# A change to a kernel

A Trainium2 kernel in raw Bass. Each change is traced through the code before it is run; then its result is given, and at the end why.

## The inputs

The reference program's inputs, by name, type and shape:

~~~text
L0_attn_x: float32 [1, 2048, 512]
L0_attn_w_qkv: float32 [512, 1536]
L0_attn_w_out: float32 [512, 512]
L0_attn_q_gain: float32 [16]
L0_ffn_gate_w: float32 [512, 8]
L0_ffn_w_gate: float32 [8, 512, 352]
L0_ffn_w_up: float32 [8, 512, 352]
L0_ffn_w_down: float32 [8, 352, 512]
L0_ffn_sw_gate: float32 [512, 704]
L0_ffn_sw_up: float32 [512, 704]
L0_ffn_sw_down: float32 [704, 512]
~~~

## The kernel

This version passes the check below. Parts that the changes do not touch are left out, as marked.

~~~python
from contextlib import ExitStack
import numpy as np
import concourse.bass as bass
import concourse.mybir as mybir
F32 = mybir.dt.float32
F32R = mybir.dt.float32r
BF16 = mybir.dt.bfloat16
I32 = mybir.dt.int32
U32 = mybir.dt.uint32
ALU = mybir.AluOpType
ACT = mybir.ActivationFunctionType
AX = mybir.AxisListType.X
P = 128
T, D = 2048, 512
NT, KC = T // P, D // P
HEADS, HD = 16, 32
HG = 4
NG = HEADS // HG
CH = 512
NC, TPC = T // CH, CH // P
E, TOPK, FH, FS = 8, 2, 352, 704
MAX_TILES = TOPK * T // P + E - 1
UNIT_EPS, LN_EPS = 1e-6, 1e-5
MASKED = -1.0e30
RSQRT_GUESS = float(0x5F3759DF)
EXP_SAFE = 80.0
STEP_AT = [0, 4, 12, 24, 40]
SLOTS = STEP_AT[-1]
PROJECT_AT = {(2, 0): 0, (2, 1): 1, (2, 2): 3, (2, 3): 4,
# ... lines 30 to 48 stand in the diff
    return min(n for n in range(STEP_AT[i], STEP_AT[i + 1]) if n not in DIRECT)
def work_at(table, slot, g):
    for (c, part), at in table.items():
        if isinstance(g, int) and g == 0 and c in (1, 2) and at < 4 and table is not NORMALISE_AT:
            at = LATE_AT.get((table is TURN_AT, c, part), at)
        ahead = c < 2 and slot >= STEP_AT[3]
        if at == slot and (not isinstance(g, int) or g + ahead < NG):
            yield g + ahead, c, part
def step_of(slot):
    i = max(n for n in range(NC) if STEP_AT[n] <= slot)
    return i, slot - STEP_AT[i]
def build(nc, x, w_qkv, w_out, q_gain, gate_w, w_gate, w_up, w_down, sw_gate, sw_up, sw_down,
          rope_cos, rope_sin, numbers, out):
    with ExitStack() as ctx:
        def sem(name):
            return ctx.enter_context(nc.semaphore(name))
        BASE = -(-nc.sbuf_base // 32) * 32
        TOP = 229344
        def at(name, offset, shape, dt):
            size = int(np.prod(shape[1:])) * (2 if dt == BF16 else 4)
            assert BASE + offset + size <= TOP, (name, offset, size)
            return nc.alloc_sbuf_tensor_at(name, shape, dt, offset=BASE + offset)
        xT_h = at("xT_h", 0, [P, KC, T], F32R)
        xT_l = at("xT_l", 32768, [P, KC, T], F32R)
        k_stack = at("k_stack", 65536, [P, HG, T], F32R)
        q_stack = at("q_stack", 98304, [P, 2, HG, CH], F32R)
        v_sb = at("v_sb", 114688, [P, NT, P], F32)
        wqkv_h = at("wqkv_h", 122880, [P, KC, 3 * P], F32R)
        wqkv_l = at("wqkv_l", 129024, [P, KC, 3 * P], F32R)
        probs = at("probs", 135168, [P, 4, HG, CH], F32)
        x_in = at("x_in", 135168, [P, 4, D], F32)
        key_sum = at("key_sum", 167936, [P, HG, CH], F32)
        qk = at("qk", 176128, [P, 2, TPC, HG, HD], F32)
# ... lines 82 to 88 stand in the diff
        sin = at("sin", 204800, [P, NC, TPC, HD // 2], F32)
        ident = at("ident", 208896, [P, P], F32)
        ident_r = at("ident_r", 206848, [P, P], F32R)
        ident_b = at("ident_b", 209408, [P, P], BF16)
        mask_b = at("mask_b", 209664, [P, P], BF16)
        ones = at("ones", 209920, [P, HD], F32)
# ... lines 95 to 97 left out
        sq_sum = at("sq_sum", 210208, [P, 2, TPC, HG], F32)
        inv_norm = at("inv_norm", 210464, [P, 2, TPC, HG], F32)
        newton = at("newton", 210592, [P, 2, TPC, HG], F32)
        shift_now = at("shift_now", 212128, [P, 2], F32)
        inv_col = at("inv_col", 210720, [P, CH // 32], F32)
        scores = ctx.enter_context(nc.psum_tensor("scores", [P, 2, 2, CH], F32))
# ... lines 104 to 109 stand in the diff
        x_loaded = [sem(f"x_loaded{n}") for n in range(4)]
        x_turned, xT_high, xT_low = sem("x_turned"), sem("xT_high"), sem("xT_low")
        w_loaded, w_high, w_low = sem("w_loaded"), sem("w_high"), sem("w_low")
        qkv_done, qkv_copied = sem("qkv_done"), sem("qkv_copied")
# ... lines 114 to 121 stand in the diff
        y_copied, y_ready = sem("y_copied"), sem("y_ready")
        y_stored = [sem(f"y_stored{n}") for n in range(2)]
        x1T_h = at("x1T_h", 0, [P, KC, T], F32R)
        x1T_l = at("x1T_l", 32768, [P, KC, T], F32R)
        x1 = at("x1", 65536, [P, NT, D], F32)
        x_res = at("x_res", 193536, [P, 4, D], F32)
        rows = at("rows", 106496, [P, 4, D], F32)
        y_raw = at("y_raw", 114688, [P, 4, NG, P], F32)
        wo_l = at("wo_l", 122880, [P, NG, D], F32R)
# ... lines 131 to 138 left out
        GATE, UP, DOWN = 0, 2 * KC * FH, 4 * KC * FH
# ... lines 140 to 145 left out
        stage = at("stage", 201728, [P, 2, D], F32)
# ... lines 147 to 155 left out
        before = at("before", R0 + 4096, [P, 2, NT, E], F32)
# ... lines 157 to 163 left out
        tiles_of = at("tiles_of", 206240, [P, E], F32)
# ... lines 165 to 232 left out
        RAW_AT = [0, KC * FH, 2 * KC * FH]
# ... lines 234 to 253 left out
        def load_y(sp, t):
            sp.dma_start(y_of(t), y_dram[:, :, t * P:(t + 1) * P].rearrange("g p t -> p g t")).then_inc(y_loaded[t % 4], 16)
            sp.dma_start(x_of(t), x_rows[t * P:(t + 1) * P, :]).then_inc(y_loaded[t % 4], 16)
        def load_piece(sp, lot, piece):
# ... lines 258 to 261 left out
            src, to = weights_of(lot)[piece], raw[:, RAW_AT[piece]:]
            if piece < 2:
                sp.dma_start(to[:, 0:KC * FH].rearrange("p (k n) -> p k n", k=KC), src.rearrange("(k p) n -> p k n", p=P)).then_inc(ffn_loaded[piece], 16)
            else:
                sp.dma_start(to[:, 0:2 * D].rearrange("p (k n) -> p k n", k=2), src[0:2 * P].rearrange("(k p) n -> p k n", p=P)).then_inc(ffn_loaded[piece], 16)
                sp.dma_start(to[0:FH - 2 * P, 2 * D:3 * D], src[2 * P:FH]).then_inc(ffn_loaded[piece], 16)
        def tail_sync(sp):
            sp.wait_ge(pv_done, SLOTS * NG)
            for n in range(2):
                sp.wait_ge(y_stored[n], 16 * NC * NG // 2)
            for t in range(TPC, NT):
# ... lines 273 to 277 left out
                if t == 2 * TPC - 1:
                    sp.wait_ge(sums_done, len(ADDING) * NG)
# ... lines 280 to 283 left out
            def store_half(t):
                sp.wait_ge(down_read, t + 1)
                sp.dma_start(half_dram[t * P:(t + 1) * P, :], stage[:, t % 2]).then_inc(half_stored[t % 2], 16)
# ... lines 287 to 314 left out
        def tail_tensor(pe):
            pe.wait_ge(wo_high, 2)
            pe.wait_ge(wo_low, 2)
            for t in range(NT):
# ... lines 319 to 322 left out
                for m, (ys, ws) in enumerate(((y_h, wo_h), (y_l, wo_h), (y_h, wo_l))):
                    for g in range(NG):
                        mm = nc.tensor.matmul(z_ps[t % 2], ys[:, t % 2, g, :], ws[:, g, :],
                                              start=(m == 0 and g == 0), stop=(m == 2 and g == NG - 1))
                mm.then_inc(projected, 1)
# ... lines 328 to 356 left out
        def pe_tile(pe, j, half, odd):
# ... lines 358 to 367 left out
            if has_last(j):
# ... lines 369 to 371 left out
                for k, (k0, kn) in enumerate(HC):
                    mm = nc.tensor.transpose(ht_ps[0:kn, k * P:(k + 1) * P], hidden[:, k0:k0 + kn], ident[:])
# ... lines 374 to 380 left out
        def pe_tile_down(pe, j):
# ... lines 382 to 386 left out
            for m, (hs, low) in enumerate(((ht_h, 0), (ht_l, 0), (ht_h, 1))):
                for k, (k0, kn) in enumerate(HC):
                    mm = nc.tensor.matmul(out_tile[:], hs[0:kn, k, :], moving(slot_before, DOWN + (low * 3 + k) * D, D, kn),
                                          start=(m == 0 and k == 0), stop=(m == 2 and k == 2))
            mm.then_inc(tile_done, 1)
        def tile_product(to, slot, first):
            for m, (xs, low) in enumerate(((xt_h, 0), (xt_l, 0), (xt_h, 1))):
                for k in range(KC):
                    mm = nc.tensor.matmul(to[:, 0:FH], xs[:, k, :], moving(slot, first + (low * KC + k) * FH, FH),
                                          start=(m == 0 and k == 0), stop=(m == 2 and k == KC - 1))
            return mm
        def turn_x_tile(pe, i, half, odd):
# ... lines 399 to 406 left out
            for k in range(KC):
                mm = nc.tensor.transpose(xt_ps[:, k * P:(k + 1) * P], x_tile[:, odd, k * P:(k + 1) * P], ident[:])
            mm.then_inc(xs_turned, 1)
        def pe_turn_x1(pe, s):
# ... lines 411 to 413 left out
            for k in range(KC):
                mm = nc.tensor.transpose(x1T_ps[s % 2][:, k * P:(k + 1) * P], x1[:, s, k * P:(k + 1) * P], ident[:])
            mm.then_inc(x1_turned, 1)
        def pe_logits(pe, s):
# ... lines 418 to 420 left out
            for m, (xs, n) in enumerate(((x1T_h, 2 * E), (x1T_l, E))):
                for k in range(KC):
                    mm = nc.tensor.matmul(logits_ps[:, first:first + n], xs[:, k, s * P:(s + 1) * P], gw_split[:, k, 0:n],
                                          start=(m == 0 and k == 0), stop=(m == 1 and k == KC - 1))
            mm.then_inc(logits_done, 1)
        def moving(slot, first, n, rows_=P):
            return ffn_w[0:rows_, bass.ds(slot, 1), first:first + n].rearrange("p a n -> p (a n)")
        def pe_shared(pe, half):
# ... lines 429 to 434 left out
            for c in range(NC + 1):
                for hc, (h0, hn) in enumerate(HC):
                    b = half * NC + c
                    if c < NC:
# ... lines 439 to 441 left out
                        for which, at_ in enumerate((GATE, UP)):
                            for m, (xs, low) in enumerate(((x1T_h, 0), (x1T_l, 0), (x1T_h, 1))):
                                for k in range(KC):
                                    mm = nc.tensor.matmul(scores[0:hn, which, n % 2, :], stationary(slot, at_, low, k, h0, hn),
# ... lines 446 to 469 left out
                    if hc == 0 and c:
# ... lines 471 to 473 left out
                        for tt in range(TPC):
# ... lines 475 to 477 left out
                            for m, (hs, low) in enumerate(((hid_h, 0), (hid_l, 0), (hid_h, 1))):
                                for k, (k0, kn) in enumerate(HC):
                                    first = DOWN + (low * 3 + k) * D
                                    mm = nc.tensor.matmul(bank[n % 2][:], hs[0:kn, k, tt * P:(tt + 1) * P], ffn_w[0:kn, slot, first:first + D],
# ... lines 482 to 519 left out
        def act_tile(act, j, half, odd):
# ... lines 521 to 525 left out
            if has_last(j):
# ... lines 527 to 530 left out
                nc.scalar.copy(ht_h[0:FH - 2 * P, 2], ht_ps[0:FH - 2 * P, 2 * P:3 * P]).then_inc(ht_high, 1)
            if has_next(j):
                act_split_x(act, j + 1, 1 - odd)
            if has_last(j):
# ... lines 535 to 540 left out
                nc.scalar.copy(y_tile[:, 1 - odd], out_tile[:]).then_inc(tile_copied, 1)
                act.wait_ge(tile_copied, j)
                act.dma_start(ys_dram[bass.ds((j - 1) * P, P), :], y_tile[:, 1 - odd]).then_inc(ys_stored[1 - odd], 16)
        def act_norm(act, c, src, done, tiles=TPC):
            act.wait_ge(ln_ready, c + 1 if done is x1_ready else NC + c + 1)
# ... lines 546 to 551 left out
        def act_shared(act, half):
            for c in range(NC):
                b = half * NC + c
                for hc, (h0, hn) in enumerate(HC):
# ... lines 556 to 567 left out
                    nc.scalar.copy(hid_h[0:hn, hc], silu[0:hn, n % 2]).then_inc(hid_high, 1)
# ... lines 569 to 578 left out
        def layernorm(n, c):
# ... lines 580 to 582 left out
            nc.vector.tensor_scalar(var_eps[:], moments[:, :, 1], LN_EPS, None, ALU.add).then_inc(ln_steps, 1)
# ... lines 584 to 596 left out
        def tail_vector(dve):
            for t in range(NT + 2):
                if t < NT:
# ... lines 600 to 604 left out
                    nc.vector.tensor_tensor(rows[:, t % 4], z_ps[t % 2], x_of(t), ALU.add).then_inc(res_added, 1)
                    dve.wait_ge(res_added, t + 1)
                    nc.vector.bn_stats(stats[:, t % TPC], rows[:, t % 4]).then_inc(ln_steps, 1)
# ... lines 608 to 625 left out
            for i in range(TPC // 2, TPC):
                t = NT - TPC + i
                nc.vector.tensor_scalar(x1[:, t], x1[:, t], moments[:, i, 0:1], rstd[:, i:i + 1],
                                        ALU.subtract, ALU.mult).then_inc(last_ready, 1)
        def dve_split_x(dve, i):
            dve.wait_ge(xt_high, i + 1)
            nc.vector.tensor_tensor(xt_l[:], xt_ps.rearrange("p (k n) -> p k n", k=KC), xt_h[:].bitcast(F32),
                                    ALU.subtract).then_inc(xt_low, 1)
        def dve_tile(dve, j, half, odd):
            if has_last(j):
# ... lines 636 to 638 left out
                nc.vector.tensor_tensor(ht_l[0:FH - 2 * P, 2], ht_ps[0:FH - 2 * P, 2 * P:3 * P],
                                        ht_h[0:FH - 2 * P, 2].bitcast(F32), ALU.subtract).then_inc(ht_low, 1)
# ... lines 641 to 652 left out
        def dve_x1T(dve, s):
            dve.wait_ge(x1T_high, s + 1)
            nc.vector.tensor_tensor(x1T_l[:, :, s * P:(s + 1) * P],
                                    x1T_ps[s % 2].rearrange("p (k n) -> p k n", k=KC),
                                    x1T_h[:, :, s * P:(s + 1) * P].bitcast(F32), ALU.subtract).then_inc(x1T_low, 1)
        def dve_shared(dve, half):
            for c in range(NC):
                b = half * NC + c
                for hc, (h0, hn) in enumerate(HC):
# ... lines 662 to 667 left out
                    nc.vector.tensor_tensor(hid_l[0:hn, hc], silu[0:hn, n % 2], hid_h[0:hn, hc].bitcast(F32), ALU.subtract).then_inc(hid_low, 1)
# ... lines 669 to 679 left out
                for tt in range(TPC):
                    n = 4 * b + tt
                    dve.wait_ge(down_done, n + 1)
                    if half == 0:
                        if n >= 2:
                            dve.wait_ge(half_stored[n % 2], 16 * (n // 2))
                        nc.vector.tensor_copy(stage[:, n % 2], bank[n % 2][:]).then_inc(down_read, 1)
                    else:
                        t = n - NT
                        nc.vector.tensor_tensor(x1[:, t], bank[n % 2][:], x1[:, t], ALU.add).then_inc(down_read, 1)
                        dve.wait_ge(down_read, n + 1)
                        nc.vector.bn_stats(stats[:, tt], x1[:, t]).then_inc(ln_steps, 1)
        def add_extras(dve, t):
            dve.wait_ge(gathered[t % 4], 32 * (t // 4 + 1))
            dve.wait_ge(half_added, t + 1)
            for k in range(TOPK):
                nc.vector.scalar_tensor_tensor(x1[:, t], extra[:, t % 4, 1 + k], weight[:, k, t:t + 1], x1[:, t],
                                               ALU.mult, ALU.add).then_inc(extras_added, 1)
# ... lines 698 to 702 left out
        step = [0]
        def done(inst):
            inst.then_inc(router_steps, 1)
            step[0] += 1
            nc.vector.wait_ge(router_steps, step[0])
        def router(dve, part):
            ve = nc.vector
# ... lines 710 to 720 left out
            elif part == 1:
# ... lines 722 to 726 left out
                for k in range(TOPK):
                    done(ve.tensor_tensor(chosen[:, k], tile_numbers[:, 0:E].unsqueeze(1).broadcast_to(wide),
                                          top_float[:, :, k:k + 1].broadcast_to(wide), ALU.is_equal))
                done(ve.tensor_tensor(chosen_b[:], chosen[:, 0], chosen[:, 1], ALU.add))
                assert step[0] == CHOSEN_STEPS
            elif part == 2:
                dve.wait_ge(counted, 1)
                done(ve.tensor_copy(total[:], counts_ps[:, NT * E:2 * NT * E].rearrange("p (t e) -> p t e", e=E)))
                src = total[:]
                for n, far in enumerate((1, 2, 4, 8)):
                    to = before[:, n % 2]
                    done(ve.tensor_copy(to[:, 0:far], src[:, 0:far]))
# ... lines 739 to 745 stand in the diff
                src = tiles_of[:]
                for n, far in enumerate((1, 2, 4)):
                    to = tile_end[:, n % 2]
                    done(ve.tensor_copy(to[:, 0:far], src[:, 0:far]))
                    done(ve.tensor_tensor(to[:, far:E], src[:, far:E], src[:, 0:E - far], ALU.add))
                    src = to
                done(ve.tensor_tensor(tile_start[:], src, tiles_of[:], ALU.subtract))
                done(ve.scalar_tensor_tensor(place[:], tile_start[:].unsqueeze(1).broadcast_to(wide), float(P), before[:, 0], ALU.mult, ALU.add))
                done(ve.tensor_tensor(place[:], place[:], counts_ps[:, 0:NT * E].rearrange("p (t e) -> p t e", e=E), ALU.add))
                for k in range(TOPK):
                    done(ve.tensor_tensor(product[:], chosen[:, k], place[:], ALU.mult))
# ... lines 757 to 778 left out
        def split_piece(pool, lot, piece):
# ... lines 780 to 782 left out
            for src, (high, low) in areas:
                one = ones[0:src.shape[0], 0:1].broadcast_to(list(src.shape))
                last = nc.gpsimd.tensor_tensor(high, src, one, ALU.mult)
            last.then_inc(ffn_high, 1)
            pool.wait_ge(ffn_high, m + 1)
            for src, (high, low) in areas:
                last = nc.gpsimd.tensor_tensor(low, src, high.bitcast(F32), ALU.subtract)
# ... lines 790 to 795 stand in the diff
            nc.gpsimd.tensor_tensor(wo_l[:], wo_raw[:], wo_h[:].bitcast(F32), ALU.subtract).then_inc(wo_low, 1)
            nc.gpsimd.tensor_tensor(gw_split[:, :, E:2 * E], gw_raw[:], gw_split[:, :, 0:E].bitcast(F32), ALU.subtract).then_inc(wo_low, 1)
        def tail_gpsimd(pool):
            for t in range(NT):
# ... lines 800 to 802 left out
                nc.gpsimd.tensor_tensor(y_l[:, t % 2], y_of(t), y_h[:, t % 2].bitcast(F32), ALU.subtract).then_inc(y_low, 1)
# ... lines 804 to 828 left out
            for t in range(NT):
# ... lines 830 to 835 left out
                nc.gpsimd.tensor_tensor(x1[:, t], x1[:, t], extra[:, t % 4, 0], ALU.add).then_inc(half_added, 1)
        x_rows = x.rearrange("b s d -> (b s) d")
        block = ctx.enter_context(nc.Block())
        def later(g):
            return not isinstance(g, int) or g > 0
# ... lines 841 to 857 left out
        def _(sp):
            for t in range(NT):
# ... lines 860 to 862 left out
                if t == 3:
                    load_w(sp, 0)
                    sp.dma_start(tile_numbers[:], numbers.rearrange("(a h) -> a h", a=1).broadcast_to([P, MAX_TILES])).then_inc(numbers_loaded, 16)
                    for to, of in ((cos, rope_cos), (sin, rope_sin)):
                        for c in range(NC):
                            sp.dma_start(to[:, c], of[c * CH:(c + 1) * CH, :].rearrange("(t p) f -> p t f", p=P)).then_inc(tables_loaded, 16)
# ... lines 869 to 890 stand in the diff
        def pe_project(g, c, tt):
            n = 4 * (NC * g + c) + tt
            if tt == 0 and c == 0:
                nc.tensor.wait_ge(w_high, g + 1)
            if later(g) or c or tt:
                nc.tensor.wait_ge(qkv_copied, n)
            tok = slice((TPC * c + tt) * P, (TPC * c + tt + 1) * P)
            for m, (xs, ws) in enumerate(((xT_h, wqkv_h), (xT_l, wqkv_h), (xT_h, wqkv_l))):
                if tt == 0 and c == 0 and m == 2:
                    nc.tensor.wait_ge(w_low, g + 1)
                for k in range(KC):
# ... lines 902 to 927 stand in the diff
                    nc.tensor.wait_ge(exp_done, 2 * n + p - 1)
                for hh in range(2):
                    h = 2 * p + hh
                    diagonal = j >= TPC * i
                    mm = nc.tensor.matmul(scores[:, p, hh, lo:CH], k_stack[0:3 * HD, h, j * P:(j + 1) * P],
                                          q_stack[0:3 * HD, i % 2, h, lo:CH], start=True, stop=not diagonal)
                    if diagonal:
                        mm = nc.tensor.matmul(scores[:, p, hh, lo:lo + P], ident_b[:], mask_b[:],
                                              start=False, stop=True)
                mm.then_inc(scores_ready, 1)
        def pe_values(g, slot):
            i, j = step_of(slot)
            n, step = SLOTS * g + slot, NC * g + i
# ... lines 941 to 943 left out
            if j == 0 and (later(g) or i):
                nc.tensor.wait_ge(y_copied, step)
            lo = max(0, (j - TPC * i) * P)
            last = TPC * (i + 1) - 1
            if slot in DIRECT:
                first = min(DIRECT & set(range(STEP_AT[i], STEP_AT[i + 1]))) == slot
                if first and (later(g) or i):
                    nc.tensor.wait_ge(sums_read, step)
# ... lines 952 to 954 left out
            for h in range(HG):
                mm = nc.tensor.matmul(y_ps[HD * h:HD * (h + 1), lo:CH],
                                      v_sb[:, j, HD * h:HD * (h + 1)], probs[:, slot % 4, h, lo:CH],
                                      start=(j == 0), stop=(j == last))
            mm.then_inc(pv_done, 1)
        def pe_sums(g, i):
            nc.tensor.wait_ge(sum_dve, added(g, STEP_AT[i + 1] - 1))
            nc.tensor.wait_ge(sum_pool, added(g, STEP_AT[i + 1] - 1))
            for h in range(HG):
                mm = nc.tensor.matmul(sums_ps[HD * h:HD * (h + 1), :], ones[:], key_sum[:, h, :], start=False, stop=False)
            mm.then_inc(sums_done, 1)
        @block.tensor
        def _(pe):
            pe.wait_ge(consts_ready, 1)
            for t in range(NT):
# ... lines 970 to 972 left out
                for k in range(KC):
                    mm = nc.tensor.transpose(scores[:, (t % 4) // 2, t % 2, k * P:(k + 1) * P],
                                             x_in[:, t % 4, k * P:(k + 1) * P], ident[:])
                mm.then_inc(x_turned, 1)
                if 0 <= t - FIRST_AFTER < TPC:
                    pe.wait_ge(xT_low, TPC)
                    pe.wait_ge(xT_high, TPC)
                    pe.wait_ge(ident_ready, 1)
# ... lines 981 to 1004 stand in the diff
        def act_copy_qkv(g, c, tt):
            C = NC * g + c
# ... lines 1007 to 1014 stand in the diff
            rows = qkv_ps[:, 0:2 * P].rearrange("p (w h d) -> p w h d", w=2, h=HG)
            nc.scalar.copy(qk[:, :, tt], rows)
            if tt == 0 and (later(g) or c):
                nc.scalar.wait_ge(q_roped, 2 * C)
                nc.scalar.wait_ge(k_roped, 2 * C)
            nc.scalar.activation(squares[:, :, tt], rows, ACT.Square)
# ... lines 1021 to 1033 stand in the diff
            if later(g) or i >= 2:
                nc.scalar.wait_ge(y_stored[i % 2], 16 * (NC // 2 * g + i // 2))
            nc.scalar.copy(y_norm[:, i % 2, :], y_ps[:]).then_inc(y_copied, 1)
        def act_exp(g, slot):
            i, j = step_of(slot)
            n = SLOTS * g + slot
            lo = max(0, (j - TPC * i) * P)
            if not later(g) and slot == 3:
                nc.scalar.wait_ge(zero_filled, 16)
            if not later(g) and slot == 0:
                nc.scalar.wait_ge(x_turned, NT)
            if later(g) or slot >= 4:
                nc.scalar.wait_ge(pv_done, n - 3)
                before = added(g if slot >= 4 else g - 1, (slot - 4) % SLOTS)
                if later(g) or before:
                    nc.scalar.wait_ge(sum_dve, before)
                    nc.scalar.wait_ge(sum_pool, before)
            for p in range(2):
                nc.scalar.wait_ge(scores_ready, 2 * n + p + 1)
                nc.scalar.activation(probs[:, slot % 4, 2 * p:2 * p + 2, lo:CH], scores[:, p, :, lo:CH], ACT.Exp,
                                     bias=shift_now[:, p:p + 1]).then_inc(exp_done, 1)
        @block.scalar
        def _(act):
            for t in range(NT):
                act.wait_ge(x_turned, t + 1)
                nc.scalar.copy(xT_h[:, :, t * P:(t + 1) * P],
# ... lines 1060 to 1068 stand in the diff
                else:
                    act.wait_ge(exp_done, 2 * SLOTS * g)
                nc.scalar.copy(shift_now[:], shift[:, bass.ds(2 * g, 2)]).then_inc(shift_copied, 1)
                act.wait_ge(shift_copied, g + 1)
                for slot in range(SLOTS):
                    act_exp(g, slot)
                    if slot in STEP_AT and (slot or later(g)):
                        i = STEP_AT.index(slot)
                        act_copy_y(g if i else g - 1, (i - 1) % NC)
# ... lines 1078 to 1084 stand in the diff
        def dve_split_w(g):
            nc.vector.wait_ge(w_loaded, 48 * (g + 1))
            if later(g):
                nc.vector.wait_ge(qkv_done, 16 * g)
            nc.vector.tensor_copy(wqkv_h[:], wqkv_raw[:]).then_inc(w_high, 1)
        def dve_rsqrt(out, work, arg, ready, steps):
            n = steps
            for do in range(2):
                if do == 0:
                    nc.vector.tensor_scalar(out.bitcast(I32), arg.bitcast(I32), 1, None, ALU.arith_shift_right).then_inc(ready, 1)
                else:
                    nc.vector.tensor_scalar(out.bitcast(I32), out.bitcast(I32), -1.0, RSQRT_GUESS, ALU.mult, ALU.add).then_inc(ready, 1)
                n += 1
                nc.vector.wait_ge(ready, n)
            for _ in range(3):
                nc.vector.scalar_tensor_tensor(work, out, -0.5, out, ALU.mult, ALU.mult).then_inc(ready, 1)
                nc.vector.wait_ge(ready, n + 1)
                nc.vector.tensor_tensor(work, work, arg, ALU.mult).then_inc(ready, 1)
                nc.vector.wait_ge(ready, n + 2)
                nc.vector.scalar_tensor_tensor(out, work, 1.5, out, ALU.add, ALU.mult).then_inc(ready, 1)
                nc.vector.wait_ge(ready, n + 3)
                n += 3
        def dve_norms(g, c):
            C = NC * g + c
            nc.vector.wait_ge(qkv_copied, 4 * (C + 1))
            nc.vector.tensor_reduce(sq_sum[:], squares[:], AX, ALU.add).then_inc(norm_steps, 1)
            nc.vector.wait_ge(norm_steps, 13 * C + 1)
            nc.vector.tensor_scalar(sq_sum[:], sq_sum[:], UNIT_EPS, None, ALU.add).then_inc(norm_steps, 1)
            nc.vector.wait_ge(norm_steps, 13 * C + 2)
            if later(g) or c:
                nc.vector.wait_ge(normed, C)
            dve_rsqrt(inv_norm[:], newton[:], sq_sum[:], norm_steps, 13 * C + 2)
            nc.vector.tensor_tensor(inv_norm[:, 0], inv_norm[:, 0],
                                    gain[:, bass.ds(HG * g, HG)].unsqueeze(1).broadcast_to([P, TPC, HG]),
                                    ALU.mult).then_inc(inv_normed, 1)
            nc.vector.wait_ge(inv_normed, C + 1)
            rows = qk[:].rearrange("p w t h d -> p (w t h) d")
            nc.vector.tensor_tensor(rows, rows, inv_norm[:].rearrange("p w t h -> p (w t h)").unsqueeze(2)
                                    .broadcast_to([P, 2 * TPC * HG, HD]), ALU.mult).then_inc(normed, 1)
            rotate(nc.vector, 0, C, c, q_products, q_roped)
        def rotate(engine, which, C, c, products, done):
            half, shape = HD // 2, [P, TPC, HG // 2, HD // 2]
            even, prod = qk[:, which, :, 0::2, :], rope_prod[:, which]
            first, second = even[:, :, :, 0:half], even[:, :, :, half:HD]
            cs, sn = [table[:, c].unsqueeze(2).broadcast_to(shape) for table in (cos, sin)]
            engine.wait_ge(normed, C + 1)
            engine.tensor_tensor(prod[:, 0], first, cs, ALU.mult)
            engine.tensor_tensor(prod[:, 1], second, sn, ALU.mult)
            engine.tensor_tensor(prod[:, 2], first, sn, ALU.mult)
            engine.tensor_tensor(prod[:, 3], second, cs, ALU.mult).then_inc(products, 1)
# ... lines 1135 to 1161 stand in the diff
            lo = max(0, (j - TPC * i) * P)
            nc.vector.wait_ge(exp_done, 2 * n + 2)
            if later(g) or added(g, slot) > 1:
                nc.vector.wait_ge(sum_dve, added(g, slot) - 1)
            if slot == first_added(i):
                if later(g) or i > ADDING[0]:
                    nc.vector.wait_ge(sums_done, sums_before(g, i))
                nc.vector.tensor_copy(key_sum[:, 0:3, :], probs[:, slot % 4, 0:3, :]).then_inc(sum_dve, 1)
            else:
                nc.vector.tensor_tensor(key_sum[:, 0:3, lo:CH], key_sum[:, 0:3, lo:CH], probs[:, slot % 4, 0:3, lo:CH],
                                        ALU.add).then_inc(sum_dve, 1)
        def dve_outputs(g, i):
            step = NC * g + i
            nc.vector.wait_ge(pv_done, SLOTS * g + STEP_AT[i + 1])
            if later(g) or i:
                nc.vector.wait_ge(y_ready, step)
            nc.vector.transpose(inv_sum[:], sums_ps[:]).then_inc(sums_read, 1)
            nc.vector.wait_ge(sums_read, step + 1)
            nc.vector.reciprocal(inv_col[:], inv_sum[:].rearrange("p (b n) -> p b n", n=32)[:, :, 0]).then_inc(sums_inverted, 1)
            nc.vector.wait_ge(sums_inverted, 2 * step + 1)
            nc.vector.transpose(inv_sum[:], inv_col[:].unsqueeze(2).broadcast_to([P, CH // 32, 32])).then_inc(sums_inverted, 1)
            nc.vector.wait_ge(sums_inverted, 2 * step + 2)
            nc.vector.wait_ge(y_copied, step + 1)
            nc.vector.tensor_tensor(y_norm[:, i % 2, :], y_norm[:, i % 2, :], inv_sum[:], ALU.mult).then_inc(y_ready, 1)
        @block.vector
        def _(dve):
            dve.wait_ge(consts_ready, 1)
            nc.vector.tensor_copy(ident_r[:], ident[:]).then_inc(ident_ready, 1)
            for t in range(NT):
                dve.wait_ge(xT_high, t + 1)
                nc.vector.tensor_tensor(xT_l[:, :, t * P:(t + 1) * P],
                                        scores[:, (t % 4) // 2, t % 2, :].rearrange("p (k n) -> p k n", k=KC),
                                        xT_h[:, :, t * P:(t + 1) * P].bitcast(F32), ALU.subtract).then_inc(xT_low, 1)
                if t == 3:
                    dve_split_w(0)
                if t == NORM_AFTER:
# ... lines 1198 to 1201 left out
                    dve.wait_ge(shift_steps, 2)
                    pairs = gain_abs[:].rearrange("p (a b) -> p a b", b=2)
                    nc.vector.tensor_tensor(shift[:], pairs[:, :, 0], pairs[:, :, 1], ALU.max).then_inc(shift_steps, 1)
                    dve.wait_ge(shift_steps, 3)
                    nc.vector.tensor_scalar(shift[:], shift[:], EXP_SAFE, 0.0, ALU.subtract, ALU.max).then_inc(shift_steps, 1)
# ... lines 1207 to 1222 stand in the diff
                    if slot not in DIRECT:
                        dve_add_keys(g, slot)
# ... lines 1225 to 1232 stand in the diff
            dve_outputs(NG - 1, NC - 1)
            tail_vector(dve)
        def pool_split_w(g):
            nc.gpsimd.wait_ge(w_high, g + 1)
            nc.gpsimd.tensor_tensor(wqkv_l[:], wqkv_raw[:], wqkv_h[:].bitcast(F32), ALU.subtract).then_inc(w_low, 1)
        def pool_rotate(g, c):
            rotate(nc.gpsimd, 1, NC * g + c, c, k_products, k_roped)
        def pool_add_keys(g, slot):
            i, j = step_of(slot)
            n = SLOTS * g + slot
# ... lines 1243 to 1249 left out
            if slot == first_added(i):
                nc.gpsimd.tensor_tensor(key_sum[:, 3, :], new, ones[:, 0:1].broadcast_to([P, CH]), ALU.mult).then_inc(sum_pool, 1)
            else:
                nc.gpsimd.tensor_tensor(key_sum[:, 3, lo:CH], key_sum[:, 3, lo:CH], new, ALU.add).then_inc(sum_pool, 1)
# ... lines 1254 to 1305 left out
~~~

## The check

Each version is built for the chip and then run in the instruction-level simulator with its race detector on. The run must end, and the outputs must be finite and agree with the reference within bounds. A version can fail by a data race, a semaphore race, a deadlock, NaN or inf, wrong values, a read of memory that it has not written, or a refusal by the build. The simulator fills memory that was never written with NaN and refuses most reads of bytes that still belong to an earlier tile. The race detector takes semaphore waits and drains, with what follows from them, as order. Queue order serves between TensorE's matmuls and transposes, except in the row-tile case below; on another engine it does not order a compute instruction's write after an earlier compute instruction's read, whatever the distance. It also counts as data races, when nothing orders them, two engines on one PSUM bank and 32-partition quadrant, reads included; two matmuls from different row tiles of one tiling mode into one bank and quadrant; and two Pool instructions in which different Q7 cores both read or both write the same 16 partitions, the cores being counted from each operand's start partition. A wait on an engine's compute instruction covers its earlier compute instructions. Most reads of SBUF or PSUM bytes last written under another tensor's name are refused, padding included.

## Change 1, to the kernel above

~~~diff
--- before.py
+++ after.py
@@ -30,19 +30,20 @@
               (3, 0): 7, (3, 1): 9, (3, 2): 10, (3, 3): 11,
               (0, 0): 25, (0, 1): 26, (0, 2): 27, (0, 3): 28,
               (1, 0): 32, (1, 1): 32, (1, 2): 34, (1, 3): 35}
-NORMALISE_AT = {(2, 0): 4, (2, 1): 5, (2, 2): 7,
-                (3, 0): 11, (3, 1): 13, (3, 2): 15,
-                (0, 0): 29, (0, 1): 30, (0, 2): 30,
-                (1, 0): 36, (1, 1): 37, (1, 2): 39}
-TURN_AT = {(2, 0): 8, (2, 1): 9, (2, 2): 10, (2, 3): 11,
-           (3, 0): 17, (3, 1): 18, (3, 2): 19, (3, 3): 20,
-           (0, 0): 32, (0, 1): 33, (0, 2): 34, (0, 3): 35,
-           (1, 0): 0, (1, 1): 1, (1, 2): 2, (1, 3): 3}
+NORMALISE_AT = {(2, 0): 4, (2, 1): 5,
+                (3, 0): 11, (3, 1): 13,
+                (0, 0): 29, (0, 1): 30,
+                (1, 0): 36, (1, 1): 37}
+TURN_AT = {(2, 0): 7, (2, 1): 8,
+           (3, 0): 15, (3, 1): 16,
+           (0, 0): 31, (0, 1): 32,
+           (1, 0): 0, (1, 1): 1}
+LOAD_W_AT = 18
 SPLIT_W_AT = 22
 SPLIT_WO_AT = 26
 DIRECT = set(range(STEP_AT[1])) | {4, 5, 6, 10, 11, 14, 15, 23, 28, 29, 30, 36, 38, 39}
 ADDING = [i for i in range(NC) if any(n not in DIRECT for n in range(STEP_AT[i], STEP_AT[i + 1]))]
-NORM_AFTER, SPLIT_AFTER = 7, 11
+NORM_AFTER = 7
 FIRST_AFTER = 5
 LATE_AT = {(False, 2, 1): 0}
 def first_added(i):
@@ -82,7 +83,8 @@
         squares = at("squares", 180224, [P, 2, TPC, HG, HD], F32)
         rope_prod = at("rope_prod", 180224, [P, 2, 4, TPC, HG // 2, HD // 2], F32)
         wqkv_raw = at("wqkv_raw", 176128, [P, KC, 3 * P], F32)
-        split = at("split", 184320, [P, 2, TPC, HG, 3, HD], F32R)
+        turned_h = at("turned_h", 184320, [P, 2, CH], F32R)
+        turned_l = at("turned_l", 188416, [P, 2, CH], F32R)
         y_norm = at("y_norm", 196608, [P, 2, CH], F32)
         inv_sum = at("inv_sum", 200704, [P, CH], F32)
         cos = at("cos", 202752, [P, NC, TPC, HD // 2], F32)
@@ -104,6 +106,7 @@
         bank = [ctx.enter_context(nc.psum_tensor(f"bank{n}", [P, CH], F32)) for n in range(4)]
         y_ps, sums_ps, qkv_ps, turn_ps = bank
         y_dram = nc.dram_tensor("y_scratch", [NG, P, T], F32, kind="Internal").ap()
+        turn_dram = nc.dram_tensor("turn_scratch", [NC, 2, 2, P, CH], F32, kind="Internal").ap()
         consts_ready, ident_ready, mask_filled = sem("consts_ready"), sem("ident_ready"), sem("mask_filled")
         tables_loaded = sem("tables_loaded")
         shift_steps, shift_copied = sem("shift_steps"), sem("shift_copied")
@@ -114,8 +117,9 @@
         norm_steps, inv_normed, sums_inverted = sem("norm_steps"), sem("inv_normed"), sem("sums_inverted")
         normed = sem("normed")
         q_products, k_products, q_roped, k_roped = sem("q_products"), sem("k_products"), sem("q_roped"), sem("k_roped")
-        split_high, split_low = sem("split_high"), sem("split_low")
-        turned, q_ready, k_ready = sem("turned"), sem("q_ready"), sem("k_ready")
+        turned, turn_high, turn_low = sem("turned"), sem("turn_high"), sem("turn_low")
+        turn_stored = [sem(f"turn_stored{n}") for n in range(2)]
+        q_stacked, k_stacked = sem("q_stacked"), sem("k_stacked")
         scores_ready, exp_done, pv_done = sem("scores_ready"), sem("exp_done"), sem("pv_done")
         sum_dve, sum_pool = sem("sum_dve"), sem("sum_pool")
         sums_done, sums_read = sem("sums_done"), sem("sums_read")
@@ -739,7 +743,7 @@
                     done(ve.tensor_tensor(to[:, far:NT], src[:, far:NT], src[:, 0:NT - far], ALU.add))
                     src = to
                 done(ve.tensor_tensor(before[:, 0], before[:, 1], total[:], ALU.subtract))
-                done(ve.tensor_scalar(tiles_of[:], before[:, 1, NT - 1], P - 1.0, None, ALU.add))
+                done(ve.tensor_scalar(tiles_of[:], before[:, 1, NT - 1], 1.0, P - 1.0, ALU.max, ALU.add))
                 done(ve.tensor_copy(tiles_int[:], tiles_of[:]))
                 done(ve.tensor_scalar(tiles_int[:], tiles_int[:], 7, None, ALU.arith_shift_right))
                 done(ve.tensor_copy(tiles_of[:], tiles_int[:]))
@@ -790,6 +794,8 @@
             last.then_inc(ffn_low, 1)
         def pool_split_wo(pool):
             pool.wait_ge(wo_loaded, 32)
+            for which in range(2):
+                pool.wait_ge(turn_stored[which], 32 * NC * NG)
             nc.gpsimd.tensor_tensor(wo_h[:], wo_raw[:], ones[:, 0:1].unsqueeze(2).broadcast_to([P, NG, D]), ALU.mult).then_inc(wo_high, 1)
             nc.gpsimd.tensor_tensor(gw_split[:, :, 0:E], gw_raw[:], ones[:, 0:1].unsqueeze(2).broadcast_to([P, KC, E]), ALU.mult).then_inc(wo_high, 1)
             pool.wait_ge(wo_high, 2)
@@ -869,22 +875,49 @@
                     sp.dma_start(gain[:], q_gain.rearrange("(a h) -> a h", a=1).broadcast_to([P, HEADS])).then_inc(tables_loaded, 16)
             sp.wait_ge(zero_made, 1)
             sp.dma_start(xs_dram.rearrange("(j p) d -> p j d", p=P), zeros[:].unsqueeze(1).broadcast_to([P, MAX_TILES, D])).then_inc(zero_filled, 16)
+            def stack(g, c, which):
+                C = NC * g + c
+                n = 2 * C + which
+                stacked, to = ((q_stacked, q_stack[:, c % 2]), (k_stacked, k_stack[:, :, c * CH:(c + 1) * CH]))[which]
+                parts = ((0, 0, 1), (0, 1, 0))[which]
+                sp.wait_ge(turn_high, n + 1)
+                sp.dma_start(turn_dram[c, which, 0], turned_h[:, which].bitcast(F32)).then_inc(turn_stored[which], 16)
+                sp.wait_ge(turn_low, n + 1)
+                sp.dma_start(turn_dram[c, which, 1], turned_l[:, which].bitcast(F32)).then_inc(turn_stored[which], 16)
+                if C:
+                    sp.wait_ge(stacked, 48 * C)
+                if which and g:
+                    sp.wait_ge(scores_ready, 2 * (SLOTS * (g - 1) + STEP_AT[3] + TPC * (c + 1)))
+                if not which and (g or c >= 2):
+                    there = g if c >= 2 else g - 1
+                    sp.wait_ge(scores_ready, 2 * (SLOTS * there + STEP_AT[(c - 2) % 4 + 1]))
+                sp.wait_ge(turn_stored[which], 32 * (C + 1))
+                for s, part in enumerate(parts):
+                    sp.dma_start(to[s * HD:(s + 1) * HD].bitcast(F32),
+                                 turn_dram[c, which, part].rearrange("(h d) n -> d h n", d=HD)).then_inc(stacked, 16)
+            def store_y(g, i):
+                step = NC * g + i
+                sp.wait_ge(y_ready, step + 1)
+                sp.dma_start(y_dram[g, :, i * CH:(i + 1) * CH], y_norm[:, i % 2, :]).then_inc(y_stored[i % 2], 16)
             def group(g):
-                for i in range(NC):
-                    if i == 2:
-                        sp.wait_ge(split_high, 4 * g + 4)
-                        sp.wait_ge(split_low, 2 * (4 * g + 4))
+                for slot in range(SLOTS):
+                    for gg, c, which in work_at(TURN_AT, slot, g):
+                        stack(gg, c, which)
+                    if slot in STEP_AT and slot:
+                        store_y(g, STEP_AT.index(slot) - 1)
+                    if slot == LOAD_W_AT:
+                        sp.wait_ge(turned, 2 * (4 * g + 4))
                         if has_following(g):
                             load_w(sp, g + 1)
                         else:
                             sp.dma_start(wo_raw[:], w_out.rearrange("(g p) n -> p g n", p=P)).then_inc(wo_loaded, 16)
                             sp.dma_start(gw_raw[:], gate_w.rearrange("(k p) n -> p k n", p=P)).then_inc(wo_loaded, 16)
-                            sp.wait_ge(y_stored[0], 16 * (NC * g + i) // 2)
+                            sp.wait_ge(y_stored[0], 16 * (NC * g + 2) // 2)
                             for t in range(TPC):
                                 load_y(sp, t)
-                    step = NC * g + i
-                    sp.wait_ge(y_ready, step + 1)
-                    sp.dma_start(y_dram[g, :, i * CH:(i + 1) * CH], y_norm[:, i % 2, :]).then_inc(y_stored[i % 2], 16)
+                store_y(g, NC - 1)
+            for which in range(2):
+                stack(0, 0, which)
             for g in range(NG):
                 group(g)
             tail_sync(sp)
@@ -902,26 +935,25 @@
                     mm = nc.tensor.matmul(qkv_ps[:, 0:3 * P], xs[:, k, tok], ws[:, k, :],
                                           start=(m == 0 and k == 0), stop=(m == 2 and k == KC - 1))
             mm.then_inc(qkv_done, 1)
-        def pe_turn(g, c, h, which):
+        def pe_turn(g, c, which):
             C = NC * g + c
-            if h == 0 and which:
-                nc.tensor.wait_ge(split_high, C + 1)
-                nc.tensor.wait_ge(split_low, 2 * (C + 1))
-            if not which:
-                nc.tensor.wait_ge(k_ready, 4 * C + h + 1)
-            elif later(g) or c or h:
-                nc.tensor.wait_ge(q_ready, 4 * C + h)
+            if which == 0:
+                nc.tensor.wait_ge(q_roped, 2 * (C + 1))
+            else:
+                nc.tensor.wait_ge(k_roped, 2 * (C + 1))
+            if later(g) or c or which:
+                nc.tensor.wait_ge(turn_low, 2 * C + which)
             for tt in range(TPC):
-                mm = nc.tensor.matmul(turn_ps[0:3 * HD, tt * P:(tt + 1) * P],
-                                      split[:, which, tt, h, :, :].rearrange("p s d -> p (s d)"), ident_r[:],
-                                      start=True, stop=True)
+                mm = nc.tensor.transpose(turn_ps[:, tt * P:(tt + 1) * P],
+                                         qk[:, which, tt].rearrange("p h d -> p (h d)"), ident[:])
             mm.then_inc(turned, 1)
         def pe_scores(g, slot):
             i, j = step_of(slot)
             n = SLOTS * g + slot
             if j == 0:
-                nc.tensor.wait_ge(q_ready, 4 * (NC * g + i + 1))
-                nc.tensor.wait_ge(k_ready, 4 * (NC * g + i + 1))
+                nc.tensor.wait_ge(q_stacked, 48 * (NC * g + i + 1))
+            if j == TPC * i:
+                nc.tensor.wait_ge(k_stacked, 48 * (NC * g + i + 1))
             lo = max(0, (j - TPC * i) * P)
             for p in range(2):
                 if later(g) or slot:
@@ -981,24 +1013,19 @@
                     pe_project(0, 0, t - FIRST_AFTER)
             pe.wait_ge(xT_low, NT)
             pe.wait_ge(xT_high, NT)
-            for h in range(HG):
-                pe_turn(0, 0, h, 1)
-                pe_turn(0, 0, h, 0)
-                pe_project(0, 1, h)
+            for which in range(2):
+                pe_turn(0, 0, which)
+                for tt in range(2 * which, 2 * which + 2):
+                    pe_project(0, 1, tt)
             def group(g):
                 for slot in range(SLOTS):
                     pe_scores(g, slot)
                     for work in work_at(PROJECT_AT, slot, g):
                         pe_project(*work)
-                    turns = list(work_at(TURN_AT, slot, g))
-                    for n, work in enumerate(turns):
-                        pe_turn(*work, 1)
-                        if n + 1 < len(turns):
-                            pe_turn(*work, 0)
+                    for work in work_at(TURN_AT, slot, g):
+                        pe_turn(*work)
                     if slot or later(g):
                         pe_values(g if slot else g - 1, (slot - 1) % SLOTS)
-                    for work in turns[-1:]:
-                        pe_turn(*work, 0)
             each_group(pe, group)
             pe_values(NG - 1, SLOTS - 1)
             tail_tensor(pe)
@@ -1007,8 +1034,7 @@
             n = 4 * C + tt
             nc.scalar.wait_ge(qkv_done, n + 1)
             if tt == 0 and (later(g) or c):
-                nc.scalar.wait_ge(split_high, C)
-                nc.scalar.wait_ge(split_low, 2 * C)
+                nc.scalar.wait_ge(turned, 2 * C)
             if tt == 0 and c == 0:
                 nc.scalar.wait_ge(w_high, g + 1)
                 nc.scalar.wait_ge(w_low, g + 1)
@@ -1021,13 +1047,12 @@
             if later(g):
                 nc.scalar.wait_ge(pv_done, SLOTS * (g - 1) + STEP_AT[3] + 4 * c + tt + 1)
             nc.scalar.copy(v_sb[:, TPC * c + tt, :], qkv_ps[:, 2 * P:3 * P]).then_inc(qkv_copied, 1)
-        def act_copy_q(g, c, h):
+        def act_turn_high(g, c, which):
             C = NC * g + c
-            nc.scalar.wait_ge(turned, 8 * C + 2 * h + 2)
-            if h == 0 and (later(g) or c >= 2):
-                there = g if c >= 2 else g - 1
-                nc.scalar.wait_ge(scores_ready, 2 * (SLOTS * there + STEP_AT[(c - 2) % 4 + 1]))
-            nc.scalar.copy(q_stack[0:3 * HD, c % 2, h, :], turn_ps[0:3 * HD, :]).then_inc(q_ready, 1)
+            nc.scalar.wait_ge(turned, 2 * C + which + 1)
+            if later(g) or c:
+                nc.scalar.wait_ge(turn_stored[which], 32 * C)
+            nc.scalar.copy(turned_h[:, which], turn_ps[:]).then_inc(turn_high, 1)
         def act_copy_y(g, i):
             step = NC * g + i
             nc.scalar.wait_ge(pv_done, SLOTS * g + STEP_AT[i + 1])
@@ -1060,9 +1085,10 @@
                                scores[:, (t % 4) // 2, t % 2, :].rearrange("p (k n) -> p k n", k=KC)).then_inc(xT_high, 1)
                 if 0 <= t - FIRST_AFTER < TPC:
                     act_copy_qkv(0, 0, t - FIRST_AFTER)
-            for h in range(HG):
-                act_copy_q(0, 0, h)
-                act_copy_qkv(0, 1, h)
+            for which in range(2):
+                act_turn_high(0, 0, which)
+                for tt in range(2 * which, 2 * which + 2):
+                    act_copy_qkv(0, 1, tt)
             def group(g):
                 if not later(g):
                     nc.scalar.wait_ge(shift_steps, 5)
@@ -1078,7 +1104,7 @@
                     for work in work_at(PROJECT_AT, slot, g):
                         act_copy_qkv(*work)
                     for work in work_at(TURN_AT, slot, g):
-                        act_copy_q(*work)
+                        act_turn_high(*work)
             each_group(act, group)
             act_copy_y(NG - 1, NC - 1)
             tail_scalar(act)
@@ -1135,27 +1161,11 @@
             engine.wait_ge(products, C + 1)
             engine.tensor_tensor(first, prod[:, 0], prod[:, 1], ALU.subtract).then_inc(done, 1)
             engine.tensor_tensor(second, prod[:, 2], prod[:, 3], ALU.add).then_inc(done, 1)
-        def dve_split(g, c):
-            C = NC * g + c
-            nc.vector.wait_ge(q_roped, 2 * (C + 1))
-            nc.vector.wait_ge(k_roped, 2 * (C + 1))
-            if later(g) or c:
-                nc.vector.wait_ge(turned, 8 * C)
-            rows = [qk[:, w].rearrange("p t h d -> p (t h) d") for w in range(2)]
-            parts = [split[:, w].rearrange("p t h s d -> p (t h) s d") for w in range(2)]
-            twice = [r.unsqueeze(2).broadcast_to([P, TPC * HG, 2, HD]) for r in rows]
-            nc.vector.tensor_copy(parts[0][:, :, 0:2, :], twice[0])
-            nc.vector.tensor_copy(parts[1][:, :, 0::2, :], twice[1]).then_inc(split_high, 1)
-            nc.vector.wait_ge(split_high, C + 1)
-            for w, low in ((0, 2), (1, 1)):
-                nc.vector.tensor_tensor(parts[w][:, :, low, :], rows[w], parts[w][:, :, 0, :].bitcast(F32),
-                                        ALU.subtract).then_inc(split_low, 1)
-        def dve_copy_k(g, c, h):
-            C = NC * g + c
-            nc.vector.wait_ge(turned, 8 * C + 2 * h + 1)
-            if later(g) and h == 0:
-                nc.vector.wait_ge(scores_ready, 2 * (SLOTS * (g - 1) + STEP_AT[3] + TPC * (c + 1)))
-            nc.vector.tensor_copy(k_stack[0:3 * HD, h, c * CH:(c + 1) * CH], turn_ps[0:3 * HD, :]).then_inc(k_ready, 1)
+        def dve_turn_low(g, c, which):
+            n = 2 * (NC * g + c) + which
+            nc.vector.wait_ge(turn_high, n + 1)
+            nc.vector.tensor_tensor(turned_l[:, which], turn_ps[:], turned_h[:, which].bitcast(F32),
+                                    ALU.subtract).then_inc(turn_low, 1)
         def dve_add_keys(g, slot):
             i, j = step_of(slot)
             n = SLOTS * g + slot
@@ -1207,16 +1217,13 @@
                     dve.wait_ge(shift_steps, 4)
                     nc.vector.tensor_scalar(shift[:], shift[:], -1.0, None, ALU.mult).then_inc(shift_steps, 1)
                     dve_norms(0, 0)
-                if t == SPLIT_AFTER:
-                    dve_split(0, 0)
-            for h in range(HG):
-                dve_copy_k(0, 0, h)
+            for which in range(2):
+                dve_turn_low(0, 0, which)
             dve_norms(0, 1)
-            dve_split(0, 1)
             def group(g):
                 for slot in range(SLOTS):
                     for work in work_at(TURN_AT, slot, g):
-                        dve_copy_k(*work)
+                        dve_turn_low(*work)
                     if slot in STEP_AT and (slot or later(g)):
                         i = STEP_AT.index(slot)
                         dve_outputs(g if i else g - 1, (i - 1) % NC)
@@ -1225,8 +1232,6 @@
                     for gg, c, stage in work_at(NORMALISE_AT, slot, g):
                         if stage == 0:
                             dve_norms(gg, c)
-                        if stage == 2:
-                            dve_split(gg, c)
                     if slot == SPLIT_W_AT and has_following(g):
                         dve_split_w(g + 1)
             each_group(dve, group)
~~~

### Trace

1. The diff, hunk by hunk.
   - Slot tables: NORMALISE_AT loses stage 2. TURN_AT has two parts per chunk (which = 0, 1) instead of four heads. LOAD_W_AT = 18 is new and SPLIT_AFTER goes.
   - SBUF: `split` (184320, 12288 bytes) becomes `turned_h` (184320) and `turned_l` (188416), 4096 bytes each.
   - DRAM: `turn_dram` [4, 2, 2, 128, 512].
   - Semaphores: split_high/low and q_ready/k_ready go. turn_high/low, turn_stored[2] and q_stacked/k_stacked come.
   - Router: `tiles_of` uses max(count, 1) + 127.
   - `pool_split_wo` waits for turn_stored.
   - SP: `stack` and `store_y` are added and the weight load moves to slot 18.
   - PE: `pe_turn` becomes four transposes into turn_ps. The `pe_scores` waits change, and so do the prologue and the group loop.
   - ACT: the `act_copy_qkv` wait becomes `turned`, `act_copy_q` becomes `act_turn_high`, and the prologue and loop change.
   - DVE: `dve_split` and `dve_copy_k` go, `dve_turn_low` comes, and the prologue and loop change.

2. Space. turned_h covers 184320 to 188416 and turned_l 188416 to 192512, inside the 12288 bytes of the old split, which ended at 196608. squares and rope_prod end at 180224 + 4096 = 184320. wqkv_raw ends at 176128 + 6144 = 182272. No overlap with a live neighbour in the attention phase appears.

3. Operands of the new transposes. `qk[:, which, tt]` flattened is [128, 4·32 = 128] F32, ident is F32, and the output is 128 columns of the F32 bank turn_ps. Four of them fill 512 columns, one 2 KiB bank. Row h·32+d then holds head h, dimension d, and the column is the token. `"(h d) n -> d h n"` gives [32, 4, 512], matching `to[s * HD:(s + 1) * HD]`. The order is q (0,0,1) and k (0,1,0), so the contraction sums qh·kh + qh·kl + ql·kh, the same three products as the removed split. The DMAs see F32 on both sides through bitcasts, so no cast arises, as the Trainium skill requires for DMAs issued from SP.

4. Does the PSUM hand-over hold? Turn n ends with `turned` n+1. ACT waits `turned, 2 * C + which + 1`, copies and raises turn_high. DVE waits `turn_high, n + 1`, subtracts and raises turn_low. The next turn waits `turn_low, 2 * C + which`. The three engines touch the turn_ps bank strictly in turn, so that closes.

5. Are turned_h and turned_l overwritten before their DMAs finish? ACT waits `turn_stored[which], 32 * C` for C > 0, which needs both stores of every earlier chunk. DVE follows through turn_high. In `stack`, the wait for 32·(C+1) stands before the three reads of turn_dram. turn_dram[c] is rewritten four chunks later. By then SP has passed the `stacked, 48 * C` wait of the previous chunk, which covers all chunks before that one. The counts are full totals, so partial DMA completions cannot satisfy them.

6. Router: `tensor_scalar(..., 1.0, P - 1.0, ALU.max, ALU.add)` gives an empty expert one tile. With m non-empty experts the total is at most 32 + m − 1 + (8 − m) = 39, exactly MAX_TILES = 4096/128 + 7. This closes.

7. Prologue on PE, by hand. The chunk (0,0) projections leave qkv_done = 4, and their copies bring qkv_copied to 4. The new lines are:
   `for which in range(2):` / `pe_turn(0, 0, which)` / `for tt in range(2 * which, 2 * which + 2):` / `pe_project(0, 1, tt)`.
   The PE queue therefore reads turn(0,0,0), project(0,1,0), project(0,1,1), turn(0,0,1), project(0,1,2), project(0,1,3).
   - turn(0,0,0) needs q_roped ≥ 2 from `dve_norms(0, 0)`, issued at t = 7, and raises turned to 1.
   - project(0,1,0): n = 4·1 + 0 = 4, `wait_ge(qkv_copied, n)` passes, and qkv_done becomes 5.
   - project(0,1,1): n = 5, so it waits for qkv_copied ≥ 5.

8. Prologue on ACT. The order is turn_high(0,0,0), copy_qkv(0,1,0), copy_qkv(0,1,1), turn_high(0,0,1), and so on. turn_high(0,0,0) needs turned ≥ 1 and passes. copy_qkv(0,1,0) has C = 1 and n = 4; `qkv_done, n + 1` = 5 passes. Next comes
   `if tt == 0 and (later(g) or c):` / `nc.scalar.wait_ge(turned, 2 * C)`.
   Here c = 1, so the condition holds and the wait is turned ≥ 2.

9. Can turned reach 2? Only `mm.then_inc(turned, 1)` in `pe_turn` raises it, once per call. The second call is turn(0,0,1), which stands on PE behind project(0,1,1). That projection waits for qkv_copied = 5. The fifth increment comes from the v_sb copy at the end of copy_qkv(0,1,0), which is itself behind the wait for turned = 2. PE waits for ACT and ACT waits for PE.

10. Is there an escape? A semaphore wait in an engine's stream holds what follows it. The Trainium skill's page on the TensorEngine allows only LDWEIGHTS to be pulled ahead, with MATMULs staying in program order, so turn(0,0,1) cannot overtake. No other printed instruction raises qkv_copied or turned. The replaced wait asked for split_high and split_low of chunk 0, which DVE produced without needing a later turn. The new wait asks for the second turn while the prologue still interleaves turns with projections.

11. Does the group loop share this? At slot 0 of group 0, projections (2,0) and (2,1) need turned ≥ 4 on ACT, while both turns of chunk 1 come at slots 0 and 1. LATE_AT puts `(2, 1)` at slot 0 for g = 0, so project(0,2,1) waits for copy_qkv(0,2,0), which waits for turned = 4. turned = 4 needs turn(0,1,1) at slot 1, behind project(0,2,1). The same circle would close there, but the prologue meets it first.

12. Other order in SP: LOAD_W_AT waits `turned, 2 * (4 * g + 4)` after the chunk-3 turns at slots 15 and 16, so qk is no longer read. wo_raw and y_of addresses are left out and not judged.

13. Weighing. Layout, operand shapes, the PSUM hand-over and the DRAM round trip close on printed lines. The prologue cycle holds on every schedule: PE at project(0,1,1) for qkv_copied 5, ACT at copy_qkv(0,1,0) for turned 2. It comes before the first attention scores, and no earlier race or refusal was found. The forecast is a deadlock.

Verdict before the run: it deadlocks (chance of passing: 3 in 100).

### Result

The version deadlocked.

~~~text
DeadlockException: Deadlock detected!
simulate(): machine quiescent with 45 timeline(s) still parked — deadlock:
  core 0 I-11783: parked on SemWait { wait: SyncWait { sync_type: semaphore, id: 121, ant_name: Some("normed"), wait_mode: sem_ge_imm, wait_value: Some(2), wait_reg: None }, receive_overhead_ns: 35 }
  core 0 I-208: parked on SemWait { wait: SyncWait { sync_type: semaphore, id: 127, ant_name: Some("turn_high"), wait_mode: sem_ge_imm, wait_value: Some(2), wait_reg: None }, receive_overhead_ns: 0 }
  core 0 I-7356: parked on SemWait { wait: SyncWait { sync_type: semaphore, id: 126, ant_name: Some("turned"), wait_mode: sem_ge_imm, wait_value: Some(2), wait_reg: None }, receive_overhead_ns: 8 }
[cut]
~~~

## Trying a fix

Steps 7 to 11 found it: `turned` 2 is ACT's wait in `copy_qkv(0,1,0)`, `turn_high` 2 fits DVE or SP, and `normed` 2 is likely Pool's; the list is cut. Chunk projections at slots 0, 7 and 32 likewise precede the last turns at 1, 8 and 32.

~~~diff
--- before.py
+++ after.py
@@ -27,8 +27,8 @@
 STEP_AT = [0, 4, 12, 24, 40]
 SLOTS = STEP_AT[-1]
-PROJECT_AT = {(2, 0): 0, (2, 1): 1, (2, 2): 3, (2, 3): 4,
-              (3, 0): 7, (3, 1): 9, (3, 2): 10, (3, 3): 11,
+PROJECT_AT = {(2, 0): 2, (2, 1): 2, (2, 2): 3, (2, 3): 4,
+              (3, 0): 9, (3, 1): 9, (3, 2): 10, (3, 3): 11,
               (0, 0): 25, (0, 1): 26, (0, 2): 27, (0, 3): 28,
-              (1, 0): 32, (1, 1): 32, (1, 2): 34, (1, 3): 35}
+              (1, 0): 33, (1, 1): 33, (1, 2): 34, (1, 3): 35}
 NORMALISE_AT = {(2, 0): 4, (2, 1): 5,
                 (3, 0): 11, (3, 1): 13,
@@ -46,5 +46,5 @@
 NORM_AFTER = 7
 FIRST_AFTER = 5
-LATE_AT = {(False, 2, 1): 0}
+LATE_AT = {(False, 2, 1): 2}
 def first_added(i):
     return min(n for n in range(STEP_AT[i], STEP_AT[i + 1]) if n not in DIRECT)
@@ -1016,6 +1016,6 @@
             for which in range(2):
                 pe_turn(0, 0, which)
-                for tt in range(2 * which, 2 * which + 2):
-                    pe_project(0, 1, tt)
+            for tt in range(TPC):
+                pe_project(0, 1, tt)
             def group(g):
                 for slot in range(SLOTS):
@@ -1088,6 +1088,6 @@
             for which in range(2):
                 act_turn_high(0, 0, which)
-                for tt in range(2 * which, 2 * which + 2):
-                    act_copy_qkv(0, 1, tt)
+            for tt in range(TPC):
+                act_copy_qkv(0, 1, tt)
             def group(g):
                 if not later(g):
~~~

On PE and ACT both turns of a chunk now precede the next chunk's first projection: the prologue finishes its turns first, and projections start at slots 2, 9 and 33 after turns at 1, 8 and 32. The wait that protects `qk` stays whole. Projections still end at slots 4, 11 and 35, so normalisation keeps its inputs. No space changes. The left-out Pool schedule and tail buffers could still hide a fault behind the deadlock. Chance of passing: 70 in 100.

The patched version passed the check.

The pass confirms that the reordered prologue and moved slots together remove the deadlock; the patched version was not run on a chip. No run tested the slots 2, 9 and 33 or the `LATE_AT` edit alone. The fault is cured: the `turned` wait and DRAM stacking stay. Given up is the interleaving of prologue turns with projections. Running turns before projections within a slot would not be enough alone (untested): for g = 0 the unpatched tables put projections (2, 0) and (2, 1) at slot 0, before the turn at slot 1, and the prologue would still have to be reordered. The reading of `normed` as Pool's is a guess at left-out lines.

## Why change 1 failed

The rule comes from the code: waits in two in-order streams form a cycle, because the release of `qk` now hangs on a turn queued behind work that needs the next fill of `qk`. In the passing kernel the same place waited for `split_high` and `split_low` of chunk 0, which DVE produced at t = 11 without any turn. The Trainium skill lets PE pull only LDWEIGHTS ahead while MATMULs stay in program order, so a chip would hang too (not run).

The trace in hindsight. The forecast was right. Steps 7 to 9 decided it, and they hold. PE's wait for `qkv_copied` 5 is not among the printed lines of the message; it follows from the code. Step 11's second circle is not shown by the run of the failing version, which stops earlier, and its order of groups leans on the left-out `each_group`. On the printed tables it stands, and two more circles wait at slots 7 and 32, which the trace did not reach. At 32 PE again stops at a projection that waits for `qkv_copied`. At 7 ACT waits for `turned` 2 * C in the copy of (3, 0), while PE's turn at slot 8 waits for a `turn_low` that needs ACT's later `act_turn_high`. The patched version lacks all of them, since both turns of a chunk come at earlier slots than the next chunk's first projection.

To carry over. When a change moves a buffer's release from one event to a later one, here from the split to the second turn, walk each engine's prologue and slot order to see that the later event is not queued behind work needing that buffer's next fill.
